# A change to a kernel

A Trainium2 kernel in raw Bass. Each change is traced through the code before it is run; then its result is given, and at the end why.

## The inputs

From the reference program:

~~~python
kernel_name = 'mk_dlrm_tower_d1_rec_r8_ae8b43'
~~~

The reference program's inputs, by name, type and shape:

~~~text
dense_ctx: float32 [512, 16]
ids: int32 [512, 39]
tbl_0: float32 [12500, 16]
tbl_1: float32 [12500, 16]
tbl_2: float32 [1000, 16]
tbl_3: float32 [1250, 16]
tbl_4: float32 [1250, 16]
tbl_5: float32 [1000, 16]
tbl_6: float32 [1250, 16]
tbl_7: float32 [125000, 16]
tbl_8: float32 [125000, 16]
tbl_9: float32 [1000, 16]
tbl_10: float32 [125000, 16]
tbl_11: float32 [125000, 16]
tbl_12: float32 [1250, 16]
tbl_13: float32 [125000, 16]
tbl_14: float32 [1250, 16]
tbl_15: float32 [1000, 16]
tbl_16: float32 [1250, 16]
tbl_17: float32 [12500, 16]
tbl_18: float32 [1000, 16]
tbl_19: float32 [12500, 16]
tbl_20: float32 [125000, 16]
tbl_21: float32 [1250, 16]
tbl_22: float32 [1250, 16]
tbl_23: float32 [12500, 16]
tbl_24: float32 [1000, 16]
tbl_25: float32 [1000, 16]
tbl_26: float32 [12500, 16]
tbl_27: float32 [1250, 16]
tbl_28: float32 [12500, 16]
tbl_29: float32 [125000, 16]
tbl_30: float32 [125000, 16]
tbl_31: float32 [12500, 16]
tbl_32: float32 [125000, 16]
tbl_33: float32 [125000, 16]
tbl_34: float32 [1250, 16]
tbl_35: float32 [12500, 16]
tbl_36: float32 [12500, 16]
tbl_37: float32 [1250, 16]
tbl_38: float32 [1000, 16]
W_top1: float32 [400, 512]
b_top1: float32 [512]
W_top2: float32 [512, 256]
b_top2: float32 [256]
W_top3: float32 [256, 1]
L0_rec_W0: float32 [128, 1521]
L0_rec_b0: float32 [128]
L0_rec_W1: float32 [128, 4992]
L0_rec_b1: float32 [128]
L0_rec_W2: float32 [128, 4992]
L0_rec_b2: float32 [128]
~~~

## The kernel

This version passes the check below. Parts that the changes do not touch are left out, as marked.

~~~python
from contextlib import ExitStack
import numpy as np
import concourse.bass as bass
from concourse import mybir
F32 = mybir.dt.float32
F32R = mybir.dt.float32r
I32 = mybir.dt.int32
ALU = mybir.AluOpType
ACT = mybir.ActivationFunctionType
AX_X = mybir.AxisListType.X
VOCABS = [12500, 12500, 1000, 1250, 1250, 1000, 1250, 125000, 125000, 1000, 125000, 125000, 1250,
          125000, 1250, 1000, 1250, 12500, 1000, 12500, 125000, 1250, 1250, 12500, 1000, 1000, 12500,
          1250, 12500, 125000, 125000, 12500, 125000, 125000, 1250, 12500, 12500, 1250, 1000]
B, FIELDS, D, H = 512, 39, 16, 128
CTX = 16
N1, N2 = 512, 256
COLS = B * D
CW = 512
CHUNKS = COLS // CW
CB = CW // D
HALF_CHUNKS = CHUNKS // 2
# ... lines 22 to 29 stand in the diff
QT = -(-SHIFTS // SPT)
QT_LAST = (SPT - 1) * FIELDS
# ... lines 32 to 34 left out
GF = 512 // H
GROUPS = -(-FIELDS // GF)
D_GROUPS = (1, 4, 6, 9)
A_GROUPS = (0, 2, 3, 5, 7, 8)
ND, NA = len(D_GROUPS), len(A_GROUPS)
D_RING, A_RING = 2, 3
# ... lines 41 to 44 left out
PART_AT = {HALF_CHUNKS: 0, CHUNKS - 1: 1}
FPG = 128 // CB
GATHERS = -(-FIELDS // FPG)
HALF_G = GATHERS // 2
LAST_G = CB * (FIELDS - FPG * (GATHERS - 1))
FPG0 = 128 // BLK_B
GATHERS0 = -(-FIELDS // FPG0)
X_ROWS0 = FIELDS + FPG0 * (GATHERS0 - 1)
# ... lines 53 to 78 stand in the diff
FIRST_DIAG_AT = {(0, 1): 1, (1, 1): 2, (1, 3): 3}
FIRST_PRODUCTS_AT = {(0, 2): 2, (0, 3): 3}
SECOND_PRODUCTS_AT = {(2, 2): (0,), (2, 3): (1, 2), (3, 0): (3, 4), (3, 1): (5, 6)}
WARM_UP = 8
GATHER_AT = ((0, 1), (0, 3), (1, 1), (1, 2), (1, 3), (2, 1), (2, 3), (3, 1), (3, 2), (3, 3))
# ... lines 84 to 86 left out
W2_FIRST = FIELDS - W2_STEP * (W2_LOADS - 1)
def fields_of(g):
    return range(g * GF, min(FIELDS, (g + 1) * GF))
D_FIELDS = [j for g in D_GROUPS for j in fields_of(g)]
D_ENDS = [sum(len(fields_of(g)) for g in D_GROUPS[:d + 1]) for d in range(ND)]
# ... lines 92 to 99 stand in the diff
assert all(len(fields_of(g)) == GF for g in A_GROUPS) and DUP == FPG * HALF_G and W2_FIRST > 0
assert len(GATHER_AT) == GATHERS and len(FIRST_GATHER_AT) == GATHERS + HALF_G
def build(nc, picks0, picks, tables, x_first, x_rows, w0a, w0b, w1, w2, biases, b1_row, ctx_in, wt1, wt1c, bt1, wt2, bt2, wt3,
          ident_in, mask_in, out):
    with ExitStack() as stack:
        def sb(name, shape, dt=F32):
            return stack.enter_context(nc.sbuf_tensor(name, shape, dt))
        def ps(name):
            return stack.enter_context(nc.psum_tensor(name, [128, 512], F32))
        def sem(name):
            return stack.enter_context(nc.semaphore(name))
# ... lines 111 to 125 left out
        bias2d = sb("bias2d", [128, 1])
        b1_rows = sb("b1_rows", [128, H])
        no_bias = sb("no_bias", [128, H])
        bt1_sb = sb("bt1_sb", [128, N1 // 128])
# ... lines 130 to 136 stand in the diff
        x1_hi = sb("x1_hi", [128, 2, CW], F32R)
        x1_lo = sb("x1_lo", [128, 2, CW], F32R)
        xt = sb("xt", [128, 2, BLKS, FIELDS])
# ... lines 140 to 149 stand in the diff
        y_sb = products[0:1, N1 // 128 + N2 // 128, :]
        wt1_sb = shifted[:, 0:3, :]
        wt2_sb = shifted[:, 3:5, :].rearrange("p a (t n) -> p (a t) n", n=N2)
        wt1c_sb, ctx_sb = shifted[0:CTX, 5, :], shifted[0:CTX, 6, :]
        quad_ps, g_ps = ps("quad_ps"), ps("g_ps")
        xt_ps, z3_ps = quad_ps[:, 0:BLKS * FIELDS], quad_ps[:, 256:512]
# ... lines 156 to 161 stand in the diff
        first_written = [sem(f"first_written{i}") for i in range(BLKS)]
        first_loaded = [sem(f"first_loaded{i}") for i in range(BLKS)]
        first_products, first_summed, first_diag = sem("first_products"), sem("first_summed"), sem("first_diag")
        gathered = [[sem(f"gathered_{half}{buf}") for buf in range(BUFS)] for half in ("first", "second")]
        written = [sem("written_first"), sem("written_second")]
        w0_loaded, late_loaded, small_loaded = sem("w0_loaded"), sem("late_loaded"), sem("small_loaded")
        w1_loaded = [sem(f"w1_loaded{part}") for part in range(3)]
        w0_ready, bias_ready = sem("w0_ready"), sem("bias_ready")
        w1_hi_ready, w1_lo_ready = sem("w1_hi_ready"), sem("w1_lo_ready")
        diag_set = sem("diag_set")
        x_loaded = [sem("x_loaded_first"), sem("x_loaded_second")]
        rows_loaded, rows_ready = sem("rows_loaded"), sem("rows_ready")
        products_ready, products_used = sem("products_ready"), sem("products_used")
# ... lines 175 to 186 stand in the diff
        out_written = sem("out_written")
        block = stack.enter_context(nc.Block())
        def buf_of(m):
# ... lines 190 to 195 stand in the diff
        def _(pool):
            def pick_rows(m, u):
                ids_now = ids_sb[:, bass.ds(m, 1), :].rearrange("p a g -> p (a g)")
                if not (isinstance(m, int) and m < 3):
# ... lines 200 to 203 left out
            def gather(m, u, g):
                parts, half, buf = 128 if g < GATHERS - 1 else LAST_G, g // HALF_G, buf_of(m)
                if g in (0, HALF_G):
                    if not (isinstance(m, int) and m < 3):
                        pool.wait_ge(written[half], 32 * (m - 1))
# ... lines 209 to 222 left out
            def add(n, i, k):
# ... lines 224 to 230 left out
                to = parts[:, i % 2, now:now + GF, :]
                if k >= ADDS - KEEP:
                    to = left[:, :, now:now + GF].rearrange("p h k -> p k h")
                nc.gpsimd.tensor_tensor(to, parts[:, i % 2, now:now + GF, :], parts[:, i % 2, more:more + GF, :],
                                        ALU.add).then_inc(pool_added, 1)
            def body(n, order=(), at=GATHER_AT):
                for i in range(BLKS):
                    for k in range(ADDS):
                        add(n, i, k)
                        for place, (m, u, g) in zip(at, order):
                            if place == (i, k):
                                gather(m, u, g)
# ... lines 243 to 266 left out
        def _(sp):
            def value(count):
                return count if isinstance(count, int) else sp.snap(sp.to_reg(count))
# ... lines 270 to 277 left out
            def load_first(i):
                sp.wait_ge(first_written[i], 48)
                cols = slice(128 * i, 128 * (i + 1))
                for s in range(SPT):
                    rows = slice(FIELDS * s, FIELDS * (s + 1))
# ... lines 283 to 287 left out
            def write_x(m, half):
                buf, there = buf_of(m), value(gathers_until(m))
                sp.wait_ge(gathered[half][buf], there)
                def write(row, g0, g1, parts):
                    dst = bass.AP(x_rows.tensor, m * XC + row * CW, [[D, parts], [FPG * CW, g1 - g0], [1, D]])
                    sp.dma_start(dst, emb[0:parts, buf, g0:g1, :]).then_inc(written[half], 16)
                if half == 0:
                    write(0, 0, HALF_G, 128)
                    write(FIELDS, 0, HALF_G, 128)
                else:
                    write(FPG * HALF_G, HALF_G, GATHERS - 1, 128)
                    write(FPG * (GATHERS - 1), GATHERS - 1, GATHERS, LAST_G)
            def load_x(m):
# ... lines 301 to 303 left out
                if isinstance(m, int) and m == 1:
                    sp.wait_ge(first_products, BLKS)
                    sp.wait_ge(transposed, BLKS)
                else:
                    before, multiplied = value(stored(m - 1)), value(QT * (m - 1))
                    sp.wait_ge(transposed, before)
                    sp.wait_ge(products_ready, multiplied)
                for half, (t0, t1) in enumerate(((0, FIRST_TILES), (FIRST_TILES, QT))):
                    for s in reversed(range(SPT)):
                        rows = slice(FIELDS * s, FIELDS * (s + 1))
                        src = bass.AP(x_rows.tensor, m * XC + (s * QT + t0) * CW, [[CW, FIELDS], [CW, t1 - t0], [1, CW]])
                        sp.dma_start(shifted[rows, t0:t1, :], src).then_inc(x_loaded[half], 16)
                        if half == 0 and s == SPT - 1:
                            for common in range(SPT):
# ... lines 318 to 331 stand in the diff
            sp.dma_start(ident[:, :], ident_in).then_inc(small_loaded, 16)
            sp.dma_start(mask[:, :], mask_in).then_inc(small_loaded, 16)
            sp.dma_start(b1_rows[:, :], b1_row.to_broadcast([128, H])).then_inc(small_loaded, 16)
# ... lines 335 to 341 left out
            write_x(2, 1)
            load_x(2)
            late = ((bt1_sb[:, :], bt1), (bt2_sb[:, :], bt2), (wt3_sb[:, :], wt3))
            for dst, src in late:
# ... lines 346 to 354 stand in the diff
                    write_x(n + 2, 1)
# ... lines 356 to 363 stand in the diff
            with sp.Fori(HALF_CHUNKS // 2, CHUNKS // 2 - 2) as h:
                for u in range(2):
                    body(2 * h + u, u)
            body(CHUNKS - 4, 0)
# ... lines 368 to 370 left out
            sp.wait_ge(products_ready, QT * (CHUNKS - 1))
            for dst, src in ((wt1_sb, wt1), (wt1c_sb, wt1c), (wt2_sb, wt2), (ctx_sb, ctx_in)):
                sp.dma_start(dst, src).then_inc(mlp_loaded, 16)
            sp.wait_ge(mlp_stored, N1 // 128 + N2 // 128 + 1)
            sp.dma_start(out, y_sb[:, :]).then_inc(out_written, 16)
            sp.wait_ge(out_written, 16)
        @block.vector
        def _(dve):
# ... lines 379 to 387 left out
            def multiply_first(i):
                dve.wait_ge(first_loaded[i], 32 * SPT)
                cols = slice(128 * i, 128 * (i + 1))
                rows = rows3[:, cols].unsqueeze(1).to_broadcast([PK, QT, 128])
                nc.vector.tensor_tensor(products[0:PK, :, cols], shifted[0:PK, :, cols], rows, ALU.mult
                                        ).then_inc(first_products, 1)
            def low_first(i):
                dve.wait_ge(x1_hi_ready, i + 1)
                cols = slice(128 * i, 128 * (i + 1))
                nc.vector.scalar_tensor_tensor(x1_lo[:, 0, cols], quad_ps[:, cols], bias_sb[:, 0:1],
                                               x1_hi[:, 0, cols].bitcast(F32), ALU.add, ALU.subtract
# ... lines 399 to 406 stand in the diff
                nc.vector.scalar_tensor_tensor(x1_lo[:, u, :], quad_ps[:, :], bias_sb[:, 0:1],
                                               x1_hi[:, u, :].bitcast(F32), ALU.add, ALU.subtract
# ... lines 409 to 412 left out
            def add_group(n, u, i, d):
                q = BLKS * n + i
                dve.wait_ge(d_filled, ND * q + d + 1)
                if d == 0:
                    if is_zero(n):
                        dve.wait_ge(xt_ready, i + 1)
                    elif i == 0:
                        dve.wait_ge(xt_ready, stored(n))
                    if not (isinstance(q, int) and q < 2):
                        dve.wait_ge(x2t_ready, q - 1)
                for at, j in enumerate(fields_of(D_GROUPS[d])):
# ... lines 424 to 428 left out
                    if k >= NDF - 2:
                        now = left[:, :, k % 2]
                        if k == NDF - 2 and not is_zero(q):
                            dve.wait_ge(x2t_ready, q)
                    nc.vector.scalar_tensor_tensor(now, d_ps[d % D_RING][:, H * at:H * (at + 1)], xt[:, u, i, j:j + 1],
                                                   before, ALU.mult, ALU.add).then_inc(vector_added, 1)
            def reduce_parts(n, i):
                q = BLKS * n + i
                dve.wait_ge(staged_ready, NA * (q + 1))
# ... lines 438 to 444 stand in the diff
                    for d in range(ND):
# ... lines 446 to 454 left out
                        if (i, d) in FIRST_PRODUCTS_AT:
# ... lines 456 to 470 stand in the diff
                        if last and (i, d) == BIAS_Z1_AT:
# ... lines 472 to 481 stand in the diff
                dve.wait_ge(w1_hi_ready, part + 1)
                nc.vector.tensor_tensor(w1_lo[:, j0:j1, :], w1_sb[:, j0:j1, :], w1_hi[:, j0:j1, :].bitcast(F32),
                                        ALU.subtract).then_inc(w1_lo_ready, 1)
# ... lines 485 to 497 left out
            diag_first(0)
# ... lines 499 to 515 stand in the diff
                pe.wait_ge(products_ready, QT * (m - 1) + t + 1)
                rows = PK if t < QT - 1 else QT_LAST
                nc.tensor.matmul(quad_ps[:, :], w0_sb[0:rows, t, :], products[0:rows, t, :],
                                 start=(t == 0), stop=(t == QT - 1)).then_inc(products_used, 1)
# ... lines 520 to 522 left out
            def transposes():
                for i in range(BLKS):
                    mm = transpose(xt_ps, i)
                mm.then_inc(transposed, 1)
            def layer0_first(i):
                pe.wait_ge(first_products, i + 1)
                cols = slice(128 * i, 128 * (i + 1))
                for t in range(QT):
                    rows = PK if t < QT - 1 else QT_LAST
                    mm = nc.tensor.matmul(quad_ps[:, cols], w0_sb[0:rows, t, :], products[0:rows, t, cols],
                                          start=(t == 0), stop=(t == QT - 1))
                mm.then_inc(first_summed, 1)
            def transpose_first(i):
                pe.wait_ge(first_loaded[i], 32 * SPT)
# ... lines 537 to 543 stand in the diff
                    d = D_GROUPS.index(g)
                    bank, filled = d_ps[d % D_RING], d_filled
                    if d >= D_RING:
                        pe.wait_ge(vector_added, NDF * q + D_ENDS[d - D_RING])
                    elif not is_zero(q):
                        pe.wait_ge(vector_added, NDF * (q - 1) + D_ENDS[ND - D_RING + d])
# ... lines 550 to 556 stand in the diff
                                            w[:, fields[0]:fields[-1] + 1, :].rearrange("p j h -> p (j h)"),
                                            start=start, stop=stop)
                if is_zero(q) and g in W1_PART_AT:
                    pe.wait_ge(w1_hi_ready, W1_PART_AT[g] + 1)
# ... lines 561 to 584 stand in the diff
                    pe.wait_ge(x1_lo_ready, i + 1)
# ... lines 586 to 608 stand in the diff
                    pe.wait_ge(z3_stored, part)
                for j in range(FIELDS):
                    mm = nc.tensor.matmul(z3_ps[:, 0:(c1 - c0) * CB], w2_sb[:, j, :],
                                          g_sb[:, j, c0 * CB - base:c1 * CB - base],
                                          start=(j == 0), stop=(j == FIELDS - 1))
                mm.then_inc(z3_ready, 1)
            def first_body():
                for i in range(BLKS):
                    for g in range(GROUPS):
# ... lines 618 to 625 stand in the diff
                            layer0(1, SECOND_L0_AT[i, g])
                        for ahead in FIRST_TRANSPOSE_AT.get((i, g), ()):
# ... lines 628 to 660 stand in the diff
            pe.wait_ge(small_loaded, 64)
# ... lines 662 to 667 left out
            pe.wait_ge(x1_hi_ready, stored(1))
# ... lines 669 to 672 left out
            body(HALF_CHUNKS, 0)
            body(HALF_CHUNKS + 1, 1)
            with pe.Fori(HALF_CHUNKS // 2 + 1, CHUNKS // 2 - 1) as h:
                for u in range(2):
# ... lines 677 to 683 stand in the diff
            def mlp1(mt, rows):
                cols = slice(128 * mt, 128 * (mt + 1))
                return nc.tensor.matmul(banks[mt][:, :], wt1_sb[:, rows, cols], z[:, rows, :],
# ... lines 687 to 704 stand in the diff
            for mt in range(N1 // 128):
                mlp1(mt, 2).then_inc(mlp_ready, 1)
            for mt in range(N2 // 128):
# ... lines 708 to 714 stand in the diff
                pe.wait_ge(mlp_stored, N1 // 128 + kt + 1)
                mm = nc.tensor.matmul(g_ps[0:1, :], wt3_sb[:, kt:kt + 1], h2[:, kt, :],
                                      start=(kt == 0), stop=(kt == N2 // 128 - 1))
            mm.then_inc(mlp_ready, 1)
        @block.scalar
        def _(act):
# ... lines 721 to 729 left out
            def store_xt_first(i):
                act.wait_ge(transposed, FIRST_BATCHES[i])
                nc.scalar.copy(xt[:, 0, i, :], rows_ps[:, FIELDS * i:FIELDS * (i + 1)]).then_inc(xt_ready, 1)
            def store_xt(n, u):
                act.wait_ge(transposed, stored(n))
                if not (isinstance(n, int) and n < 2):
                    act.wait_ge(vector_added, NDF * BLKS * (n - 1))
# ... lines 737 to 744 stand in the diff
                if isinstance(m, int) and m == 1:
# ... lines 746 to 751 stand in the diff
                act.wait_ge(a_filled, NA * q + a + 1)
                if a == 0:
                    if i == 0 and not is_zero(n):
                        act.wait_ge(xt_ready, stored(n))
                    if not (isinstance(q, int) and q < 2):
                        act.wait_ge(x2t_ready, q - 1)
                for at, j in enumerate(fields_of(A_GROUPS[a])):
                    last = nc.scalar.activation(parts[:, i % 2, 2 + GF * a + at, :],
# ... lines 760 to 774 stand in the diff
                nc.scalar.activation(z[:, 2, cols], z3_ps[:, 0:cols.stop - cols.start], ACT.Identity, bias=bias2d[:, :]
                                     ).then_inc(z3_stored, 1)
            def first_body():
                for i in range(BLKS):
                    for a in range(NA):
# ... lines 780 to 784 left out
                        if (i, a) == SECOND_ROWS_AT:
# ... lines 786 to 816 stand in the diff
            def split_w1(part):
                j0, j1 = W1_PARTS[part], W1_PARTS[part + 1]
                act.wait_ge(w1_loaded[part], 16)
                nc.scalar.copy(w1_hi[:, j0:j1, :], w1_sb[:, j0:j1, :]).then_inc(w1_hi_ready, 1)
# ... lines 821 to 825 left out
            for i in range(BLKS):
                last = nc.scalar.copy(diag[:, i, :, FIELDS], mask[:, :])
            last.then_inc(diag_set, 1)
# ... lines 829 to 837 left out
            act.wait_ge(bias_ready, 1)
# ... lines 839 to 866 stand in the diff
def kernel(**inputs):
    import concourse.bacc as bacc
    from concourse.bass_utils import run_bass_kernel_spmd
    a = {k: np.asarray(v) for k, v in inputs.items()}
# ... lines 871 to 873 left out
    first = np.zeros(GATHERS * FPG, np.int32)
# ... lines 875 to 887 left out
    s = QT * np.arange(SPT)[:, None, None] + np.arange(QT)[None, None, :]
    k = (j + s) % FIELDS
    j = np.broadcast_to(j, k.shape)
    w0a = w0[:, j, k].transpose(1, 2, 3, 0).reshape(PK, QT, H)
# ... lines 892 to 898 stand in the diff
        "biases": np.stack([a[f"L0_rec_b{i}"] for i in range(3)], axis=1),
# ... lines 900 to 917 left out
~~~

## The check

Each version is built for the chip and then run in the instruction-level simulator with its race detector on. The run must end, and the outputs must be finite and agree with the reference within bounds. A version can fail by a data race, a semaphore race, a deadlock, NaN or inf, wrong values, a read of memory that it has not written, or a refusal by the build. The simulator fills memory that was never written with NaN and refuses most reads of bytes that still belong to an earlier tile.

## Change 1, to the kernel above

~~~diff
--- before.py
+++ after.py
@@ -22,8 +22,9 @@
 HB = B // 2
 BLK_B = 128 // D
 BLKS = CW // 128
-PAIRS = BLKS // 2
-HALF_B = BLK_B // 2
+TILES = 4
+TILE_P = 128 // TILES
+TILE_B = BLK_B // TILES
 SHIFTS = FIELDS // 2 + 1
 SPT = 128 // FIELDS
 PK = SPT * FIELDS
@@ -53,26 +54,20 @@
 LAST_G0 = BLK_B * (FIELDS - FPG0 * (GATHERS0 - 1))
 PICKS0, PICKS = BLKS * GATHERS0 + GATHERS0, CHUNKS * GATHERS + GATHERS
 BUFS = 2
-L0_AT = {(1, 7): 0, (1, 9): 1, (2, 1): 2, (2, 3): 3, (2, 5): 4, (2, 8): 5, (3, 0): 6}
-PART_L0_AT = {(1, 8): 0, (2, 0): 1, (2, 2): 2, (2, 5): 3, (2, 8): 4, (3, 0): 5, (3, 2): 6}
-LATE_L0_AT = {(1, 7): 0, (2, 0): 1, (2, 1): 2, (2, 3): 3, (2, 5): 4, (3, 0): 5, (3, 2): 6}
-TRANSPOSE_AT, STORE_XT_AT = (1, 3), (1, 2)
+L0_AT = {(1, 8): 0, (2, 0): 1, (2, 1): 2, (2, 3): 3, (2, 6): 4, (2, 9): 5, (3, 1): 6}
+TRANSPOSE_AT, STORE_XT_AT = (1, 3), (1, 1)
 LAYER2_AT, STORE_Z3_AT = (1, 6), (1, 3)
-G_AT, STORE_G_AT = (3, 3), {(3, 3): 0, (3, 4): 1}
-LAST_G_AT, STORE_LAST_G_AT = (1, 0), {(1, 0): 1, (1, 1): 0}
-REDUCE_AT, FIRST_REDUCE_AT = 1, 2
-HIGH_X1_AT, LOW_X1_AT, SUM_X1_AT, BIAS_Z1_AT = (3, 0), (3, 1), (0, 0), (1, 2)
-PART_HIGH_X1_AT, PART_LOW_X1_AT = (3, 2), (3, 2)
-LATE_HIGH_X1_AT, LATE_LOW_X1_AT = (3, 2), (3, 2)
-PRODUCTS_AT = {(0, 3): (0,), (1, 0): (1,), (1, 2): (2,), (1, 3): (3,), (2, 0): (4, 5), (2, 2): (6,)}
-LATE_PRODUCTS_AT = {(1, 0): (0,), (1, 2): (1, 2), (1, 3): (3,), (2, 0): (4,), (2, 2): (5,), (2, 3): (6,)}
+G_AT, STORE_G_AT, VECTOR_STORE_G_AT = (1, 0), {(0, 5): 1, (1, 0): 2}, {(0, 3): (3, 0)}
+BEHIND_G = (1, 2)
+STORE_Z2_AT = (1, 4)
+REDUCE_AT, FIRST_REDUCE_AT = 0, 2
+HIGH_X1_AT, LOW_X1_AT, SUM_X1_AT, BIAS_Z1_AT = (3, 1), (3, 2), (0, 0), (1, 2)
+PRODUCTS_AT = {(1, 1): (0,), (1, 2): (1, 2), (1, 3): (3,), (2, 0): (4,), (2, 1): (5,), (2, 2): (6,)}
 FIRST_TILES = 4
-ROWS_AT, LATE_ROWS_AT = (0, 5), (1, 0)
-LATE = (1,)
+ROWS_AT = (1, 1)
 FIRST_TRANSPOSE_AT, FIRST_STORE_XT_AT = {(0, 4): (1,), (1, 4): (2, 3)}, {(0, 2): (1,), (1, 2): (2, 3)}
 FIRST_BATCHES = (1, 2, 4, 4)
 FIRST_L0_AT, FIRST_HIGH_X1_AT = 5, 3
-FIRST_G_AT, FIRST_STORE_G_AT = (3, 8), (3, 5)
 SECOND_TRANSPOSE_AT, SECOND_STORE_XT_AT, SECOND_ROWS_AT = (2, 7), (2, 5), (2, 4)
 SECOND_L0_AT = {(3, 1): 0, (3, 2): 1, (3, 3): 2, (3, 4): 3, (3, 5): 4, (3, 6): 5, (3, 7): 6}
 SECOND_HIGH_X1_AT, FIRST_SUM_X1_AT = (3, 4), (2, 1)
@@ -92,8 +87,6 @@
 NDF = len(D_FIELDS)
 W1_PARTS = (0, 3 * GF, 6 * GF, FIELDS)
 W1_PART_AT = {0: 0, 3: 1, 6: 2}
-def is_late(n):
-    return isinstance(n, int) and n in LATE
 def is_zero(count):
     return isinstance(count, int) and count == 0
 assert ADDS == 2 * KEEP and ND % D_RING == 0 and NA * BLKS % A_RING == 0 and sorted(D_GROUPS + A_GROUPS) == list(range(GROUPS))
@@ -130,7 +123,7 @@
         bt2_sb = sb("bt2_sb", [128, N2 // 128])
         wt3_sb = sb("wt3_sb", [128, N2 // 128])
         ident = sb("ident", [FIELDS, FIELDS])
-        mask = sb("mask", [128, HALF_B])
+        mask = sb("mask", [128, TILE_B])
         shifted = sb("shifted", [128, QT, CW])
         rows3 = sb("rows3", [PK, CW])
         products = sb("products", [128, QT, CW])
@@ -140,10 +133,10 @@
         parts = sb("parts", [128, 2, 2 + NA * GF, H])
         left = sb("left", [128, H, PARTS_LEFT])
         x2t = sb("x2t", [128, BLKS, H])
-        diag = sb("diag", [128, BLKS, HALF_B, FIELDS + 1])
-        g_sb = sb("g_sb", [128, FIELDS, HB])
+        diag = sb("diag", [128, BLKS, TILE_B, FIELDS + 1])
+        g_sb = sb("g_sb", [128, FIELDS + 1, HB])
         z = sb("z", [128, 3, B])
-        w1_sb = g_sb[:, :, 0:H]
+        w1_sb = g_sb[:, 0:FIELDS, 0:H]
         w0b_sb = g_sb[0:PK, 0:QT, H:2 * H]
         h1 = products[:, 0:N1 // 128, :]
         h2 = products[:, N1 // 128:N1 // 128 + N2 // 128, :]
@@ -156,6 +149,7 @@
         rows_ps = ps("rows_ps")
         d_ps = [ps(f"d_ps{r}") for r in range(D_RING)]
         a_ps = [ps(f"a_ps{r}") for r in range(A_RING)]
+        g_banks = [g_ps, quad_ps, rows_ps, a_ps[1]]
         ids0_loaded, ids_loaded = sem("ids0_loaded"), sem("ids_loaded")
         rows_picked, first_picked = sem("rows_picked"), sem("first_picked")
         first_gathered = [sem(f"first_gathered{i}") for i in range(BLKS)]
@@ -175,12 +169,13 @@
         x1_hi_ready, x1_lo_ready = sem("x1_hi_ready"), sem("x1_lo_ready")
         z1_summed, z1_biased = sem("z1_summed"), sem("z1_biased")
         transposed, xt_ready = sem("transposed"), sem("xt_ready")
-        diag_copied = [sem("diag_copied_first"), sem("diag_copied_second")]
+        diag_copied = sem("diag_copied")
         d_filled, a_filled = sem("d_filled"), sem("a_filled")
         vector_added, pool_added = sem("vector_added"), sem("pool_added")
         staged_ready = sem("staged_ready")
         x2t_ready = sem("x2t_ready")
-        g_ready, g_stored = sem("g_ready"), sem("g_stored")
+        g_ready, g_stored, vector_stored = sem("g_ready"), sem("g_stored"), sem("vector_stored")
+        z2_ready = sem("z2_ready")
         z3_ready, z3_stored = sem("z3_ready"), sem("z3_stored")
         mlp_ready, mlp_stored = sem("mlp_ready"), sem("mlp_stored")
         mlp_loaded = sem("mlp_loaded")
@@ -190,6 +185,11 @@
             return 0 if isinstance(m, int) and m == 1 else 1
         def gathers_until(m):
             return 16 * HALF_G * (1 if isinstance(m, int) and m < 2 else m - 1)
+        def g_made(r):
+            return g_banks[r][:, 0:BLKS * TILE_B * (FIELDS + 1)].rearrange("p (i b j) -> p j i b", i=BLKS, b=TILE_B)
+        def g_kept(n, r):
+            kept = g_sb[:, :, n * CB % HB:n * CB % HB + CB]
+            return kept.rearrange("p j (i r b) -> p j i r b", i=BLKS, r=TILES)[:, :, :, r, :]
         def stored(m):
             return m + BLKS
         @block.gpsimd
@@ -318,14 +318,13 @@
                                 rows = slice(FIELDS * common, FIELDS * (common + 1))
                                 src = bass.AP(x_rows.tensor, m * XC, [[CW, FIELDS], [1, CW]])
                                 sp.dma_start(rows3[rows, :], src).then_inc(rows_loaded, 16)
-            def copy_diag(n, u, pair):
-                transposed_now, taken_before = value(stored(n)), value(PAIRS * (n - 1) + pair + 1)
+            def copy_diag(n, u):
+                transposed_now, taken_before = value(stored(n)), value(n)
                 sp.wait_ge(xt_ready, transposed_now)
                 sp.wait_ge(g_ready, taken_before)
-                blks = slice(2 * pair, 2 * pair + 2)
                 for b in range(BLK_B):
                     rows = slice(D * b, D * (b + 1))
-                    sp.dma_start(diag[rows, blks, b % HALF_B, 0:FIELDS], xt[rows, u, blks, :]).then_inc(diag_copied[pair], 16)
+                    sp.dma_start(diag[rows, :, b % TILE_B, 0:FIELDS], xt[rows, u, :, :]).then_inc(diag_copied, 16)
             sp.dma_start(picks0_sb[:, :], picks0).then_inc(ids0_loaded, 16)
             sp.dma_start(picks_sb[:, :], picks).then_inc(ids_loaded, 16)
             sp.dma_start(bias_sb[:, :], biases).then_inc(small_loaded, 16)
@@ -346,9 +345,10 @@
                 sp.dma_start(dst, src).then_inc(late_loaded, 16)
             def load_w2(j, count):
                 sp.dma_start(w2_sb[:, bass.ds(j, count), :], w2[:, bass.ds(j, count), :]).then_inc(late_loaded, 16)
-            def body(n, u, w2_at=None, loading=True, writing=True):
-                copy_diag(n, u, 0)
-                copy_diag(n, u, 1)
+            def body(n, u, w2_at=None, loading=True, writing=True, first=False):
+                copy_diag(n, u)
+                if first:
+                    write_x(n + 2, 0)
                 if w2_at is not None:
                     load_w2(*w2_at)
                 if loading:
@@ -356,8 +356,7 @@
                     load_x(n + 2)
                 if writing:
                     write_x(n + 3, 0)
-            write_x(3, 0)
-            body(1, 1, (0, W2_FIRST))
+            body(1, 1, (0, W2_FIRST), first=True)
             with sp.Fori(1, HALF_CHUNKS // 2) as h:
                 for u in range(2):
                     body(2 * h + u, u, ((2 * h + u) * W2_STEP - (2 * W2_STEP - W2_FIRST), W2_STEP))
@@ -399,8 +398,8 @@
                                                ).then_inc(x1_lo_ready, 1)
             def diag_first(i):
                 dve.wait_ge(xt_ready, FIRST_BATCHES[i])
-                x = rows_ps[:, FIELDS * i:FIELDS * (i + 1)].unsqueeze(1).to_broadcast([128, HALF_B, FIELDS])
-                at = mask[:, :].unsqueeze(2).to_broadcast([128, HALF_B, FIELDS])
+                x = rows_ps[:, FIELDS * i:FIELDS * (i + 1)].unsqueeze(1).to_broadcast([128, TILE_B, FIELDS])
+                at = mask[:, :].unsqueeze(2).to_broadcast([128, TILE_B, FIELDS])
                 nc.vector.tensor_tensor(diag[:, i, :, 0:FIELDS], x, at, ALU.mult).then_inc(first_diag, 1)
             def low_x1(n, u):
                 dve.wait_ge(x1_hi_ready, stored(n))
@@ -438,7 +437,7 @@
                 dve.wait_ge(vector_added, NDF * (q + 1))
                 dve.wait_ge(pool_added, ADDS * (q + 1))
                 if not is_zero(n):
-                    dve.wait_ge(g_ready, PAIRS * (n - 1) + i // 2 + 1)
+                    dve.wait_ge(g_ready, n)
                 nc.vector.tensor_reduce(x2t[:, i, :], left[:, :, :], AX_X, ALU.add).then_inc(x2t_ready, 1)
             def first_body():
                 for i in range(BLKS):
@@ -456,15 +455,16 @@
                             multiply_first(FIRST_PRODUCTS_AT[i, d])
                         for t in SECOND_PRODUCTS_AT.get((i, d), ()):
                             multiply_l0(1, t)
+            def store_g(n, r):
+                dve.wait_ge(g_ready, n + 1)
+                if n == HALF_CHUNKS:
+                    dve.wait_ge(z2_ready, 1)
+                nc.vector.tensor_copy(g_kept(n, r), g_made(r)).then_inc(vector_stored, 1)
             def body(n, u, last=False):
-                late = is_late(n)
-                low_x1_at = (PART_LOW_X1_AT if isinstance(n, int) and n in PART_AT else
-                             LATE_LOW_X1_AT if late else LOW_X1_AT)
-                products_at = LATE_PRODUCTS_AT if late else PRODUCTS_AT
                 for i in range(BLKS):
                     for d in range(ND):
                         add_group(n, u, i, d)
-                        if d == (FIRST_REDUCE_AT if i == 0 and isinstance(n, int) and n == 1 else REDUCE_AT):
+                        if d == (FIRST_REDUCE_AT if i == 0 and n == 1 else REDUCE_AT):
                             reduce_parts(n - (i == 0), (i - 1) % BLKS)
                         if (i, d) == SUM_X1_AT:
                             sum_x1(n)
@@ -472,10 +472,12 @@
                             dve.wait_ge(z1_summed, CHUNKS)
                             nc.vector.tensor_scalar(z[:, 0, :], z[:, 0, :], bias0d[:, :], None, ALU.add
                                                     ).then_inc(z1_biased, 1)
-                        if (i, d) == low_x1_at and not last:
+                        for r in VECTOR_STORE_G_AT.get((i, d), ()):
+                            store_g(n - 1, r)
+                        if (i, d) == LOW_X1_AT and not last:
                             low_x1(n + 1, 1 - u)
                         if not last:
-                            for t in products_at.get((i, d), ()):
+                            for t in PRODUCTS_AT.get((i, d), ()):
                                 multiply_l0(n + 1, t)
             def split_w1(part):
                 j0, j1 = W1_PARTS[part], W1_PARTS[part + 1]
@@ -499,17 +501,17 @@
             first_body()
             low_x1(1, 1)
             body(1, 1)
-            with dve.Fori(1, HALF_CHUNKS // 2) as h:
-                for u in range(2):
-                    body(2 * h + u, u)
+            for n in range(2, HALF_CHUNKS):
+                body(n, n % 2)
             body(HALF_CHUNKS, 0)
             body(HALF_CHUNKS + 1, 1)
-            with dve.Fori(HALF_CHUNKS // 2 + 1, CHUNKS // 2 - 1) as h:
-                for u in range(2):
-                    body(2 * h + u, u)
+            for n in range(HALF_CHUNKS + 2, CHUNKS - 2):
+                body(n, n % 2)
             body(CHUNKS - 2, 0)
             body(CHUNKS - 1, 1, last=True)
             reduce_parts(CHUNKS - 1, BLKS - 1)
+            for r in (3, 0):
+                store_g(CHUNKS - 1, r)
         @block.tensor
         def _(pe):
             def layer0(m, t):
@@ -537,7 +539,7 @@
                 if i in FIRST_BATCHES:
                     pe.wait_ge(first_diag, i)
                 transpose(rows_ps, i).then_inc(transposed, 1)
-            def layer1(n, u, i, g, transposing=False, starting=False, ending=False, g_of=None):
+            def layer1(n, u, i, g, transposing=False, starting=False, ending=False, making_g=False):
                 q = BLKS * n + i
                 fields = fields_of(g)
                 if g in D_GROUPS:
@@ -550,7 +552,9 @@
                 else:
                     a = A_GROUPS.index(g)
                     bank, filled = a_ps[(NA * i + a) % A_RING], a_filled
-                    if a >= A_RING or not is_zero(q):
+                    if (i, g) == BEHIND_G and not is_zero(n):
+                        pe.wait_ge(vector_stored, 2 * n - 1)
+                    elif a >= A_RING or not is_zero(q):
                         pe.wait_ge(staged_ready, NA * q + a - A_RING + 1)
                 def multiply(x, w, start=False, stop=False):
                     return nc.tensor.matmul(bank[:, 0:H * len(fields)], x[:, u, 128 * i:128 * (i + 1)],
@@ -561,24 +565,24 @@
                 multiply(x1_hi, w1_hi, start=True)
                 if is_zero(q) and g in W1_PART_AT:
                     pe.wait_ge(w1_lo_ready, W1_PART_AT[g] + 1)
-                elif g_of:
-                    if is_zero(g_of[0]):
-                        pe.wait_ge(first_diag, 2 * g_of[1] + 2)
+                elif making_g:
+                    if isinstance(n, int) and n == 1:
+                        pe.wait_ge(first_diag, BLKS)
                     else:
-                        pe.wait_ge(diag_copied[g_of[1]], 16 * BLK_B * g_of[0])
+                        pe.wait_ge(diag_copied, 16 * BLK_B * (n - 1))
                 elif transposing:
                     pe.wait_ge(rows_loaded, 16 * SPT * (n + 1))
                 elif starting:
                     pe.wait_ge(xt_ready, stored(n + 1))
                 multiply(x1_hi, w1_lo)
-                if g_of:
-                    if not is_zero(PAIRS * g_of[0] + g_of[1]):
-                        pe.wait_ge(g_stored, 2 * (PAIRS * g_of[0] + g_of[1]))
+                if making_g:
+                    if not (isinstance(n, int) and n == 1):
+                        pe.wait_ge(vector_stored, 2 * (n - 1))
                 elif transposing:
                     if is_zero(n):
                         pe.wait_ge(z1_summed, 1)
                     else:
-                        pe.wait_ge(g_stored, 2 * PAIRS * n - 1)
+                        pe.wait_ge(g_stored, 2 * n)
                 elif ending:
                     pe.wait_ge(x1_hi_ready, i + 2 if is_zero(n) and i < BLKS - 1 else stored(n + 1))
                 elif is_zero(n) and g == 0:
@@ -586,23 +590,27 @@
                 elif i == 0 and g == 0:
                     pe.wait_ge(x1_lo_ready, stored(n))
                 multiply(x1_lo, w1_hi, stop=True).then_inc(filled, 1)
-            def g_pair(n, pair):
-                for i in (2 * pair, 2 * pair + 1):
-                    for r in range(2):
-                        rows = slice(64 * r, 64 * r + 64)
-                        bank = g_ps if r == 0 else rows_ps if pair == 0 else quad_ps
-                        at = HALF_B * (FIELDS + 1) * (i % 2)
-                        if i == 2 * pair and r == 0:
-                            pe.wait_ge(x2t_ready, BLKS * n + 2 * pair + 2)
-                        elif i == 2 * pair and pair == 1 and not (isinstance(n, int) and n == CHUNKS - 1):
+            def make_g(n):
+                for i in range(BLKS):
+                    for r in range(TILES):
+                        rows, at = slice(TILE_P * r, TILE_P * (r + 1)), TILE_B * (FIELDS + 1) * i
+                        if i == 0 and r == 0:
+                            pe.wait_ge(x2t_ready, BLKS * (n + 1))
+                        elif i == 0 and r == 1 and not (isinstance(n, int) and n == CHUNKS - 1):
                             pe.wait_ge(z1_summed, n + 2)
-                        mm = nc.tensor.matmul(bank[:, at:at + HALF_B * (FIELDS + 1)], x2t[rows, i, :],
+                        elif i == 0 and r == 3:
+                            if isinstance(n, int) and n == CHUNKS - 1:
+                                pe.wait_ge(staged_ready, NA * BLKS * CHUNKS)
+                            else:
+                                pe.wait_ge(staged_ready, NA * BLKS * (n + 1) + NA - 1)
+                        mm = nc.tensor.matmul(g_banks[r][:, at:at + TILE_B * (FIELDS + 1)], x2t[rows, i, :],
                                               diag[rows, i, :, :].rearrange("p b j -> p (b j)"), start=True, stop=True)
                 mm.then_inc(g_ready, 1)
             def layer2(part):
                 c0, c1 = PARTS[part]
                 base = 0 if c0 < HALF_CHUNKS else HB
-                pe.wait_ge(g_stored, 2 * PAIRS * c1)
+                pe.wait_ge(g_stored, 2 * c1)
+                pe.wait_ge(vector_stored, 2 * c1)
                 if part == 0:
                     pe.wait_ge(late_loaded, 16 * (3 + W2_LOADS))
                 else:
@@ -618,8 +626,7 @@
                         transposing = (i, g) == SECOND_TRANSPOSE_AT
                         starting = SECOND_L0_AT.get((i, g)) == 0
                         ending = i < BLKS - 1 and g == GROUPS - 2
-                        g_of = (0, 0) if (i, g) == FIRST_G_AT else None
-                        layer1(0, 0, i, g, transposing, starting, ending, g_of)
+                        layer1(0, 0, i, g, transposing, starting, ending)
                         if transposing:
                             transposes()
                         if (i, g) in SECOND_L0_AT:
@@ -628,33 +635,28 @@
                             transpose_first(ahead)
                         if i < BLKS - 1 and g == FIRST_L0_AT:
                             layer0_first(i + 1)
-                        if g_of:
-                            g_pair(*g_of)
             def body(n, u, last=False):
                 part = PART_AT.get(n) if isinstance(n, int) else None
-                late = is_late(n)
-                l0_at = LATE_L0_AT if late else PART_L0_AT if part is not None else L0_AT
                 for i in range(BLKS):
                     for g in range(GROUPS):
                         transposing = not last and (i, g) == TRANSPOSE_AT
-                        starting = not last and l0_at.get((i, g)) == 0
+                        starting = not last and L0_AT.get((i, g)) == 0
                         ending = not last and (i, g) == (BLKS - 1, GROUPS - 2)
-                        g_of = (n, 0) if (i, g) == G_AT else (n - 1, 1) if (i, g) == LAST_G_AT else None
                         if part is not None and (i, g) == LAYER2_AT:
                             if not last:
                                 pe.wait_ge(xt_ready, stored(n + 1))
                             else:
-                                pe.wait_ge(g_stored, 2 * PAIRS * n - 1)
+                                pe.wait_ge(g_stored, 2 * n)
                             layer2(part)
-                        layer1(n, u, i, g, transposing, starting, ending, g_of)
+                        layer1(n, u, i, g, transposing, starting, ending, (i, g) == G_AT)
                         if transposing:
                             transposes()
-                        if not last and (i, g) in l0_at:
-                            if part is not None and l0_at[i, g] == 0:
+                        if not last and (i, g) in L0_AT:
+                            if part is not None and L0_AT[i, g] == 0:
                                 pe.wait_ge(z3_stored, part + 1)
-                            layer0(n + 1, l0_at[i, g])
-                        if g_of:
-                            g_pair(*g_of)
+                            layer0(n + 1, L0_AT[i, g])
+                        if (i, g) == G_AT:
+                            make_g(n - 1)
             pe.wait_ge(w1_loaded[0], 16)
             for _ in range(WARM_UP):
                 nc.tensor.matmul(g_ps[:, :], w1_sb[:, 0, :], w1_sb[:, 0:GF, :], start=True, stop=True)
@@ -677,7 +679,7 @@
                     body(2 * h + u, u)
             body(CHUNKS - 2, 0)
             body(CHUNKS - 1, 1, last=True)
-            banks = [rows_ps, d_ps[0], d_ps[1], a_ps[0]]
+            banks = [d_ps[0], d_ps[1], a_ps[0], a_ps[2]]
             last_q = BLKS * CHUNKS - 1
             pe.wait_ge(mlp_loaded, 16 * 4)
             pe.wait_ge(z1_biased, 1)
@@ -687,18 +689,17 @@
                                         start=False, stop=(rows == 2))
             for mt in range(N1 // 128):
                 if mt == 0:
-                    pe.wait_ge(g_stored, 2 * (PAIRS * CHUNKS - 1))
-                elif mt == 1:
                     pe.wait_ge(vector_added, NDF * (last_q + 1))
-                elif mt == 3:
+                elif mt == 2:
                     pe.wait_ge(staged_ready, NA * (last_q + 1))
                 nc.tensor.matmul(banks[mt][:, :], wt1c_sb[:, 128 * mt:128 * (mt + 1)], ctx_sb[:, :],
                                  start=True, stop=False)
                 mlp1(mt, 0)
-            pe.wait_ge(diag_copied[1], 16 * BLK_B * (CHUNKS - 1))
-            g_pair(CHUNKS - 1, 1)
+            pe.wait_ge(diag_copied, 16 * BLK_B * (CHUNKS - 1))
+            pe.wait_ge(vector_stored, 2 * (CHUNKS - 1))
+            make_g(CHUNKS - 1)
             layer2(2)
-            pe.wait_ge(g_stored, 2 * PAIRS * CHUNKS)
+            pe.wait_ge(z2_ready, 2)
             for mt in range(N1 // 128):
                 mlp1(mt, 1)
             pe.wait_ge(z3_stored, 3)
@@ -708,7 +709,7 @@
                 for kt in range(N1 // 128):
                     if mt == 0:
                         pe.wait_ge(mlp_stored, kt + 1)
-                    mm = nc.tensor.matmul(a_ps[1 + mt][:, :], wt2_sb[:, kt, 128 * mt:128 * (mt + 1)], h1[:, kt, :],
+                    mm = nc.tensor.matmul((a_ps[1], rows_ps)[mt][:, :], wt2_sb[:, kt, 128 * mt:128 * (mt + 1)], h1[:, kt, :],
                                           start=(kt == 0), stop=(kt == N1 // 128 - 1))
                 mm.then_inc(mlp_ready, 1)
             for kt in range(N2 // 128):
@@ -737,8 +738,7 @@
                     if isinstance(n, int) and n == 2:
                         act.wait_ge(first_diag, BLKS)
                     else:
-                        act.wait_ge(diag_copied[0], 16 * BLK_B * (n - 2))
-                        act.wait_ge(diag_copied[1], 16 * BLK_B * (n - 2))
+                        act.wait_ge(diag_copied, 16 * BLK_B * (n - 2))
                 nc.scalar.copy(xt[:, u, :, :], xt_ps.rearrange("p (i j) -> p i j", j=FIELDS)).then_inc(xt_ready, 1)
             def store_rows(m):
                 act.wait_ge(rows_loaded, 16 * SPT * m)
@@ -746,6 +746,7 @@
                     act.wait_ge(first_diag, BLKS)
                 else:
                     act.wait_ge(products_ready, QT * (m - 1))
+                    act.wait_ge(g_stored, 2 * (m - 1))
                 nc.scalar.copy(rows_ps[0:PK, :], rows3[:, :]).then_inc(rows_ready, 1)
             def stage(n, u, i, a):
                 q = BLKS * n + i
@@ -760,15 +761,15 @@
                                                 a_ps[(NA * i + a) % A_RING][:, H * at:H * (at + 1)],
                                                 ACT.Copy, scale=xt[:, u, i, j:j + 1])
                 last.then_inc(staged_ready, 1)
-            def store_g(n, pair, r, half):
-                col = n * CB + 2 * pair * BLK_B
-                act.wait_ge(g_ready, PAIRS * n + pair + 1)
-                bank = g_ps if r == 0 else rows_ps if pair == 0 else quad_ps
-                g = bank[:, 0:2 * HALF_B * (FIELDS + 1)].rearrange("p (i b j) -> p j i b", i=2, b=HALF_B)
-                to = g_sb[:, :, bass.ds(col - half * HB, 2 * BLK_B)].rearrange("p j (i r b) -> p j i r b", i=2, r=2)
-                nc.scalar.copy(to[:, :, :, r, :], g[:, 0:FIELDS, :, :])
-                z2 = z[:, 1, bass.ds(col, 2 * BLK_B)].rearrange("p (i r b) -> p i r b", i=2, r=2)
-                nc.scalar.copy(z2[:, :, r, :], g[:, FIELDS, :, :]).then_inc(g_stored, 1)
+            def store_g(n, r):
+                act.wait_ge(g_ready, n + 1)
+                if n == 0:
+                    act.wait_ge(w1_lo_ready, 3)
+                nc.scalar.copy(g_kept(n, r), g_made(r)).then_inc(g_stored, 1)
+            def store_z2(half):
+                act.wait_ge(vector_stored, 2 * HALF_CHUNKS * (half + 1))
+                act.wait_ge(g_stored, 2 * HALF_CHUNKS * (half + 1))
+                nc.scalar.copy(z[:, 1, HB * half:HB * (half + 1)], g_sb[:, FIELDS, :]).then_inc(z2_ready, 1)
             def store_z3(part):
                 cols = slice(PARTS[part][0] * CB, PARTS[part][1] * CB)
                 act.wait_ge(z3_ready, part + 1)
@@ -786,31 +787,25 @@
                             store_rows(1)
                         if (i, a) == SECOND_STORE_XT_AT:
                             store_xt(1, 1)
-                        if (i, a) == FIRST_STORE_G_AT:
-                            act.wait_ge(w1_lo_ready, 3)
-                            store_g(0, 0, 0, 0)
-                            store_g(0, 0, 1, 0)
                         if (i, a) == SECOND_HIGH_X1_AT:
                             high_x1(1, 1)
-            def body(n, u, half, last=False, half_before=None):
+            def body(n, u, last=False):
                 part = PART_AT.get(n) if isinstance(n, int) else None
-                late = is_late(n)
-                high_x1_at = PART_HIGH_X1_AT if part is not None else LATE_HIGH_X1_AT if late else HIGH_X1_AT
                 for i in range(BLKS):
                     for a in range(NA):
                         stage(n, u, i, a)
-                        if (i, a) == (LATE_ROWS_AT if late else ROWS_AT) and not last:
+                        if (i, a) == ROWS_AT and not last:
                             store_rows(n + 1)
+                        if (i, a) == STORE_XT_AT and not last:
+                            store_xt(n + 1, 1 - u)
                         if part is not None and (i, a) == STORE_Z3_AT:
                             store_z3(part)
-                        if (i, a) == STORE_XT_AT and not last:
-                            store_xt(n + 1, 1 - u)
-                        if (i, a) == high_x1_at and not last:
+                        if (i, a) == HIGH_X1_AT and not last:
                             high_x1(n + 1, 1 - u)
-                        if (i, a) in STORE_LAST_G_AT:
-                            store_g(n - 1, 1, STORE_LAST_G_AT[i, a], half if half_before is None else half_before)
                         if (i, a) in STORE_G_AT:
-                            store_g(n, 0, STORE_G_AT[i, a], half)
+                            store_g(n - 1, STORE_G_AT[i, a])
+                        if n == HALF_CHUNKS and (i, a) == STORE_Z2_AT:
+                            store_z2(0)
             def load_w1(part):
                 j0, j1 = W1_PARTS[part], W1_PARTS[part + 1]
                 nc.scalar.dma_start(w1_sb[:, j0:j1, :], w1[:, j0:j1, :]).then_inc(w1_loaded[part], 16)
@@ -839,28 +834,20 @@
             high_first(0)
             split_w1(2)
             first_body()
-            body(1, 1, 0)
-            with act.Fori(1, HALF_CHUNKS // 2) as h:
-                for u in range(2):
-                    body(2 * h + u, u, 0)
-            body(HALF_CHUNKS, 0, 1, half_before=0)
-            body(HALF_CHUNKS + 1, 1, 1)
-            with act.Fori(HALF_CHUNKS // 2 + 1, CHUNKS // 2 - 1) as h:
-                for u in range(2):
-                    body(2 * h + u, u, 1)
-            body(CHUNKS - 2, 0, 1)
-            body(CHUNKS - 1, 1, 1, last=True)
-            store_g(CHUNKS - 1, 1, 0, 1)
-            store_g(CHUNKS - 1, 1, 1, 1)
+            for n in range(1, CHUNKS):
+                body(n, n % 2, last=n == CHUNKS - 1)
+            for r in (1, 2):
+                store_g(CHUNKS - 1, r)
+            store_z2(1)
             store_z3(2)
-            banks = [rows_ps, d_ps[0], d_ps[1], a_ps[0]]
+            banks = [d_ps[0], d_ps[1], a_ps[0], a_ps[2]]
             for mt in range(N1 // 128):
                 act.wait_ge(mlp_ready, mt + 1)
                 nc.scalar.activation(h1[:, mt, :], banks[mt][:, :], ACT.Relu, bias=bt1_sb[:, mt:mt + 1]
                                      ).then_inc(mlp_stored, 1)
             for mt in range(N2 // 128):
                 act.wait_ge(mlp_ready, N1 // 128 + mt + 1)
-                nc.scalar.activation(h2[:, mt, :], a_ps[1 + mt][:, :], ACT.Relu, bias=bt2_sb[:, mt:mt + 1]
+                nc.scalar.activation(h2[:, mt, :], (a_ps[1], rows_ps)[mt][:, :], ACT.Relu, bias=bt2_sb[:, mt:mt + 1]
                                      ).then_inc(mlp_stored, 1)
             act.wait_ge(mlp_ready, N1 // 128 + N2 // 128 + 1)
             nc.scalar.copy(y_sb[:, :], g_ps[0:1, :]).then_inc(mlp_stored, 1)
@@ -892,7 +879,7 @@
     w0b = w0[:, k, j].transpose(1, 2, 3, 0).reshape(PK, QT, H).copy()
     w0b[:FIELDS, 0] = 0
     by_j = lambda w: w.reshape(H, FIELDS, H).transpose(2, 1, 0)
-    mask = (np.arange(128)[:, None] // D % HALF_B == np.arange(HALF_B)[None, :]).astype(np.float32)
+    mask = (np.arange(128)[:, None] // D % TILE_B == np.arange(TILE_B)[None, :]).astype(np.float32)
     arrays = {
         "picks0": picks0, "picks": picks, "tables": tables, "w0a": w0a, "w0b": w0b,
         "w1": by_j(a["L0_rec_W1"]), "w2": by_j(a["L0_rec_W2"]),
~~~

### Trace

**Step 1. The diff, hunk by hunk.**
- Constants: TILES=4, TILE_P=32, TILE_B=2 replace the pairs; the late and part schedules go, and L0_AT, PRODUCTS_AT, ROWS_AT and others move.
- Buffers: mask [128,2]; diag [128,4,2,40]; g_sb gains row 39; w1_sb is its first 39 rows.
- Banks: g_banks = g_ps, quad_ps, rows_ps, a_ps[1].
- Semaphores: one diag_copied; vector_stored and z2_ready are new.
- SP: one copy_diag per chunk; write_x(3,0) moves behind copy_diag(1).
- Vector: REDUCE_AT 0, store_g of r=3 and r=0, loops unrolled.
- PE: make_g(n-1) in body n at (1,0); the BEHIND_G wait; tail banks change.
- Scalar: store_g of r=1 and r=2, store_z2, loops unrolled.
- Host: mask pattern modulo 2.

**Step 2. Shapes and values.** CHUNKS=16, CB=32, HB=256, BLKS=4. Row tile r holds batches 2r and 2r+1 of a block. `diag[rows, :, b % TILE_B, 0:FIELDS]` fills a row's own slot, while `diag_first` leaves zero in the other. Output columns are 80i + 40b + j, at most 320 of 512. `g_made` gives [128,40,4,2]; `g_kept` places batch 8i+2r+b, also [128,40,4,2]. Row 39 is the mask sum, which is z2. Space: g_sb grows 1024 bytes per partition, while diag shrinks 1280. The indices agree.

**Step 3. Row tiles and banks.** Each matmul has K=32 from partition 0, 32, 64 or 96. The Trainium skill lists all four as row tile positions and warns that different row tiles must not write one bank together. Here tile r always writes g_banks[r], four distinct banks. Neighbouring layer1 matmuls go to a_ps[0] and d_ps. No PE collision is present.

**Step 4. Is g_ps free for make_g(n-1)?** Vector reads it at r=0. PE waits `vector_stored, 2 * (n - 1)` in layer1(1,0). At n=2 that is 2, both stores of chunk 0; at n=15 it is 28. The tail waits 30. Free.

**Step 5. quad_ps.** In body n, make_g(n-1) waits z1_summed n+1, the sum of chunk n, which follows low_x1 on Vector and high_x1 on Scalar. The transposes at (1,3) wait `g_stored, 2 * n`, both Scalar stores of chunk n-1. Layer2 at (1,6) waits xt_ready in body 8 and g_stored 2n in body 15; layer0 starts at (1,8) behind xt_ready and, in body 8, z3_stored. In the tail, could make_g(15) overwrite z3_ps of part 1 before its read? The r=1 matmul has no wait of its own, but `elif mt == 2: pe.wait_ge(staged_ready, NA * (last_q + 1))` comes earlier, and the last stage follows store_z3(1) on Scalar's FIFO. That closes it.

**Step 6. rows_ps.** store_rows(n+1) at (1,1) waits products_ready 7n and g_stored 2n, so g tile 2 of chunk n-1 is already read. make_g(n) in the next body waits z1_summed n+2, and Vector sums chunk n+1 only after its products. Is r=2 covered by the wait at r=1? That wait precedes it on PE. Covered.

**Step 7. a_ps[1].** Bank 1 serves a=1 and a=4 of each block. In body n make_g(n-1) waits staged_ready 24n+5: a=0 to a=4 of block 0. For n=1 that is 29. The next filling is block 1, a=1, g=2, exactly BEHIND_G; it waits vector_stored 2n-1. Vector stores in order (3,0), so count 2n-1 is r=3. The replaced staged wait is implied by 24n+5. A reversed store order would race, but it is not reversed.

**Step 8. Could body n deadlock around make_g?** PE at (1,0) needs x2t_ready 4n. Vector reduces (n-1,3) at (0,0), or (0,2) for n=1, before its blocking store_g at (0,3). PE needs staged a=4, and Scalar blocks only after a=5. PE has finished block 0's g=9, so Vector's (0,3) is reachable. Scalar's store at (0,5) then resumes; BEHIND_G needs Vector's first store only. Scalar at (1,1) waits for the transposes at (1,3); PE gets there because a=2 needs only older stages and g_stored 2n came after (1,0). Vector at (1,1) waits for rows, produced by Scalar at (1,1). No cycle.

**Step 9. New product and layer0 places.** Tile 0 is multiplied at Vector (1,1) and used at PE (1,8); tiles 1 and 2 at (1,2) for (2,0), (2,1); tile 3 at (1,3) for (2,3); 4 at (2,0) for (2,6); 5 at (2,1) for (2,9); 6 at (2,2) for (3,1). Each needs a D group PE has already filled: groups 1, 4, 6, 9 stand at d=0 to 3. high_x1 at (3,1) needs tile 6, used after layer1(3,1), before a=2's group 3. low_x1 at (3,2) follows. Reachable.

**Step 10. SP and Pool.** copy_diag(n) waits g_ready n, met in PE body n at (1,0), as the removed second pair was. write_x(3,0) now waits for g_ready 1. That needs chunk 0 reduced and PE early in body 1. A Pool gather of chunk 4 waits written 96; a Pool stopped there in body 1 has already issued the gathers of chunks 0 and 1 and finished chunk 0's adds, which g_ready 1 requires. The exact gather order is left out, but the x2t and staged waits do not need block 0 of chunk 1 added. No cycle is shown.

**Step 11. diag_copied and xt.** Eight DMAs of 16 give 128 per chunk. make_g(n-1) waits 128(n-1); chunk n's copies start only after g_ready n, so later DMAs cannot fill that count early. store_xt(n+1) waits 128(n-1) before reusing xt, and n=1 waits first_diag. The diag overwrite follows g_ready. No ambiguous semaphore wait appears.

**Step 12. x2t.** reduce_parts(n,i) waits g_ready n, so make_g(n-1) has read all four blocks. At Vector (1,0) of body n the needed make_g stands before PE's (1,1). Closed on both order and liveness.

**Step 13. g_sb reuse.** Chunk 0's Scalar stores wait w1_lo_ready 3; Vector's wait g_ready 1, which PE raises after its own w1_lo_ready waits. w0b's columns are reached only from chunk 4. In body 8 layer2(0) waits both counts at 16. Chunk 8 stores wait g_ready 9, issued after layer2 on PE. store_z2(0) on Scalar at (1,4) reads row 39; Vector's chunk 8 store waits `z2_ready, 1`, and Scalar's own stores wait g_ready 9, which PE raises behind staged_ready counts of Scalar stages later than store_z2(0). vector_stored 16 is reached at Vector (0,3) of body 8, so store_z2 ends.

**Step 14. Tail.** mlp1 uses d_ps, a_ps[0], a_ps[2], behind the final vector_added and staged_ready. layer2(2) waits 32 on both store counts, so a_ps[1], rows_ps and g_ps are free for the later layers. mlp1(mt,1) waits z2_ready 2. Scalar reads the same bank names in the same order.

**Step 15. Weighing.** No fault was found. The riskiest new access is the a_ps[1] borrowing; `pe.wait_ge(vector_stored, 2 * n - 1)` together with the 24n+5 stage wait closes it. Remaining doubt lies in unseen lines, Pool's gather order, and builder limits on the tile at partition 96. The forecast is a pass.

Verdict before the run: it passes the check (chance of passing: 83 in 100).

### Result

The version passed the check.

## Why change 1 passed

A near version failed with a data race:

~~~text
RaceCondition: Single-core race (core 0)
READ(g_sb) without proper synchronization with prior op WRITE(g_sb) which is Activation instruction #1638, but this READ is only synchronized with Activation instructions through #1637.
Prior Instruction I-9665 : ACT TensorCopy wait:S[g_ready]>=16 out=[dt.float32@g_sb_set+230:[[10240, 128], [256, 40], [8, 4], [1, 2]]] in=[dt.float32@a_ps1_set:[[512, 128], [1, 40], [40, 8]]]  update:S[g_stored]++1
Current Instruction I-9669 : ACT TensorCopy wait:S[vector_stored]>=32 out=[dt.float32@z_set+768:[[1536, 128], [1, 256]]] in=[dt.float32@g_sb_set+9984:[[10240, 128], [1, 256]]]  update:S[z2_ready]++1
~~~

From that version to this one:

~~~diff
--- before.py
+++ after.py
@@ -56,7 +56,7 @@
 BUFS = 2
 L0_AT = {(1, 8): 0, (2, 0): 1, (2, 1): 2, (2, 3): 3, (2, 6): 4, (2, 9): 5, (3, 1): 6}
-TRANSPOSE_AT, STORE_XT_AT = (1, 4), (1, 3)
+TRANSPOSE_AT, STORE_XT_AT = (1, 3), (1, 1)
 LAYER2_AT, STORE_Z3_AT = (1, 6), (1, 3)
-G_AT, STORE_G_AT, VECTOR_STORE_G_AT = (1, 0), {(0, 5): 3, (1, 0): 1}, {(0, 3): (2, 0)}
+G_AT, STORE_G_AT, VECTOR_STORE_G_AT = (1, 0), {(0, 5): 1, (1, 0): 2}, {(0, 3): (3, 0)}
 BEHIND_G = (1, 2)
 STORE_Z2_AT = (1, 4)
@@ -511,5 +511,5 @@
             body(CHUNKS - 1, 1, last=True)
             reduce_parts(CHUNKS - 1, BLKS - 1)
-            for r in (2, 0):
+            for r in (3, 0):
                 store_g(CHUNKS - 1, r)
         @block.tensor
@@ -554,5 +554,5 @@
                     bank, filled = a_ps[(NA * i + a) % A_RING], a_filled
                     if (i, g) == BEHIND_G and not is_zero(n):
-                        pe.wait_ge(g_stored, 2 * n - 1)
+                        pe.wait_ge(vector_stored, 2 * n - 1)
                     elif a >= A_RING or not is_zero(q):
                         pe.wait_ge(staged_ready, NA * q + a - A_RING + 1)
@@ -747,5 +747,5 @@
                 else:
                     act.wait_ge(products_ready, QT * (m - 1))
-                    act.wait_ge(vector_stored, 2 * (m - 1) - 1)
+                    act.wait_ge(g_stored, 2 * (m - 1))
                 nc.scalar.copy(rows_ps[0:PK, :], rows3[:, :]).then_inc(rows_ready, 1)
             def stage(n, u, i, a):
@@ -769,4 +769,5 @@
             def store_z2(half):
                 act.wait_ge(vector_stored, 2 * HALF_CHUNKS * (half + 1))
+                act.wait_ge(g_stored, 2 * HALF_CHUNKS * (half + 1))
                 nc.scalar.copy(z[:, 1, HB * half:HB * (half + 1)], g_sb[:, FIELDS, :]).then_inc(z2_ready, 1)
             def store_z3(part):
@@ -836,5 +837,5 @@
             for n in range(1, CHUNKS):
                 body(n, n % 2, last=n == CHUNKS - 1)
-            for r in (3, 1):
+            for r in (1, 2):
                 store_g(CHUNKS - 1, r)
             store_z2(1)
~~~

The place that could most easily have broken is `store_z2`, where Scalar reads row 39 of `g_sb`, half written by Scalar's own `store_g`. Two waits stand before the copy: `vector_stored` for tiles 3 and 0, and `act.wait_ge(g_stored, 2 * HALF_CHUNKS * (half + 1))` for Scalar's tiles 1 and 2, that is 16 for half 0 and 32 for half 1.

The near version lacked the second wait. Its message names I-9665, Scalar's write from `a_ps1` at offset 230 (chunk 15's column 224 plus 6, so r=3 there), and I-9669, the read of row 39 at 9984 = 39·256, waiting only `vector_stored>=32`. The checker found that read ordered only through Scalar instruction #1637, not #1638. Program order on one engine did not count.

The deciding rule comes from the message: a read of what the same engine wrote needs a wait that covers the write's completion, or an explicit drain. The Trainium skill's Vector page supports it: it reports stale same-engine reads on Vector and says AWS's compiler treats same-engine read-after-write as needing a semaphore. This Scalar pair on a chip is not run.

Half 0 was likely ordered through PE's `g_stored, 2 * n` wait before the transposes and `store_xt`; the message names only the tail.

The trace in hindsight. The pass was reached without naming the wait that mattered: step 13 followed `store_z2(0)` for its end and for later overwriting, and step 14 for `z2_ready` 2, but neither asked what orders Scalar's read of row 39 after Scalar's own writes. The `a_ps[1]` counts of step 7 recount: 24n+5, 29 at n=1, and 2n-1. Steps 13 and 14 use 16 and 32 for layer2's counts; `PARTS`, which sets them, is left out. Step 10 rests on the left-out gather order. The pass settles, for the simulator, the doubts about gather order and the tile at partition 96; it settles nothing for the chip.

To carry over. When a change makes an engine read a buffer that several engines fill, check for a completion wait on each writer's semaphore, the reading engine's own included.
